# A change to a kernel

A Trainium2 kernel in raw Bass. Each change is traced through the code before it is run; then its result is given, and at the end why.

## The inputs

The reference program's inputs, by name, type and shape:

~~~text
x: float32 [3327, 256]
adj: float32 [3327, 3327]
L0_gnn_W: float32 [256, 256]
L0_gnn_We: float32 [8, 1]
L0_gnn_be: float32 [8]
L0_gnn_a_src: float32 [8, 32]
L0_gnn_a_dst: float32 [8, 32]
L0_gnn_Wr: float32 [256, 256]
L0_gnn_br: float32 [256]
L0_ffn_ln1_w: float32 [256]
L0_ffn_ln2_w: float32 [256]
L0_ffn_wq: float32 [256, 256]
L0_ffn_wk: float32 [128, 256]
L0_ffn_wv: float32 [128, 256]
L0_ffn_wo: float32 [256, 256]
L0_ffn_router_w: float32 [8, 256]
L0_ffn_w1: float32 [8, 682, 256]
L0_ffn_w2: float32 [8, 256, 682]
L0_ffn_w3: float32 [8, 682, 256]
~~~

## The kernel

This version passes the check below. Parts that the changes do not touch are left out, as marked.

~~~python
from contextlib import ExitStack
import numpy as np
import concourse.bass as bass
from concourse import mybir
F32 = mybir.dt.float32
F32R = mybir.dt.float32r
U32 = mybir.dt.uint32
I32 = mybir.dt.int32
ALU = mybir.AluOpType
ACT = mybir.ActivationFunctionType
AX_X = mybir.AxisListType.X
P = 128
N = 3327
NT = -(-N // P)
NP = NT * P
C = 256
KC = C // P
GH, GD = 8, 32
ROW = C + GH
Q4 = 4
QW = NP // Q4
# ... lines 22 to 28 stand in the diff
NQK = 6
QKV = (NQK + 2) * HD
SCALE = HD ** -0.5
EPS_RMS = 1e-6
NE = 8
HID = 682
HH = HID // 2
KH = -(-HID // P)
LIST = (2 * NP + NE * (P - 1)) // P + (2 * NP + NE * (P - 1)) // P % 2
ZW = LIST * C // 16
def zero(v):
    return isinstance(v, int) and v == 0
def tiles(eng, body):
    for b in range(2):
        body(0, b)
    with eng.Fori(1, NT // 2) as i:
        for b in range(2):
            body(i, b)
def fours(eng, body):
    for b in range(4):
        body(0, b)
    with eng.Fori(1, NT // 4) as i:
        for b in range(4):
            body(i, b)
    for b in range(NT % 4):
        body(NT // 4, b)
def rounds(eng, body, last=NT // 2):
    body(1)
    with eng.Fori(2, last) as i:
        body(i)
def spread(nc, link, stats, mean, diff, raw, var, done):
    m0, v0, m1, v1 = (stats[:, :, k] for k in (1, 2, 4, 5))
    link(nc.vector.tensor_tensor(mean, m0, m1, ALU.add))
    link(nc.vector.tensor_scalar(mean, mean, 0.5, None, ALU.mult))
    link(nc.vector.tensor_tensor(diff, m0, m1, ALU.subtract))
    link(nc.vector.scalar_tensor_tensor(diff, diff, 0.25, diff, ALU.mult, ALU.mult))
    link(nc.vector.tensor_tensor(raw, v0, v1, ALU.add))
    link(nc.vector.scalar_tensor_tensor(raw, raw, 1.0 / C, diff, ALU.mult, ALU.add))
    nc.vector.tensor_scalar(var, raw, EPS, None, ALU.add).then_inc(done, 1)
def table(nc, d, s):
    with ExitStack() as ctx:
        sb = lambda name, shape, dt=F32: ctx.enter_context(nc.sbuf_tensor(name, shape, dt))
        pb = lambda name: ctx.enter_context(nc.psum_tensor(name, [P, 512], F32))
        sem = lambda name: ctx.enter_context(nc.semaphore(name))
        wcat = sb("wcat", [P, KC, C + 2 * GH])
        wnat = sb("wnat", [P, KC, C])
        ablk = sb("ablk", [P, KC, 2 * GH])
        wrT = sb("wrT", [P, KC, C])
        br = sb("br", [P, C])
        be = sb("be", [P, GH])
        xn = [sb(f"xn{b}", [P, C]) for b in range(2)]
        xnT = [sb(f"xnT{b}", [P, KC, P]) for b in range(2)]
        hs = [sb(f"hs{b}", [P, ROW + GH]) for b in range(2)]
        stats = sb("stats", [P, NT, 6])
        mean, diff, var, rstd = (sb(n, [P, NT]) for n in ("mean", "diff", "var", "rstd"))
        psT = pb("psT")
        psH, psR = ([pb(f"ps{n}{b}") for b in range(2)] for n in "HR")
        psW = pb("psW")[:, 0:KC * 2 * GH].rearrange("p (k n) -> p k n", k=KC)
# ... lines 87 to 92 stand in the diff
        varred = sem("varred")
        rooted = sem("rooted")
        xn_ready = sem("xn_ready")
        xnT_ps = sem("xnT_ps")
        xnT_ready = sem("xnT_ready")
        proj = sem("proj")
        hs_ready = sem("hs_ready")
        based = sem("based")
        step = sem("step")
# ... lines 102 to 109 stand in the diff
            def store(i, b):
                sp.wait_ge(hs_ready, 2 * i + b + 1)
                sp.dma_start(d.table[bass.ds(i * (2 * P) + b * P, P), :], hs[b][:, 0:ROW]).then_inc(table_out[b], 16)
            tiles(sp, store)
            sp.wait_ge(based, NT)
            sp.dma_start(d.base[:, :].rearrange("(t p) c -> p t c", p=P), s.x1[:, :, :]).then_inc(s.base_out, 16)
            for b in range(2):
                sp.wait_ge(table_out[b], 16 * (NT // 2))
        @block.gpsimd
        def _(pool):
            for b in range(3):
                nc.gpsimd.memset(s.rows[b][:, :, :], 0.0)
        @block.scalar
        def _(act):
            for dst, src in ((wnat, d.w), (wcat[:, :, 0:C], d.wT), (wrT, d.wrT)):
                act.dma_start(dst[:, :, :], src[:, :].rearrange("(k p) n -> p k n", p=P)).then_inc(weights_in, 16)
            act.dma_start(ablk[:, :, :], d.ablk[:, :].rearrange("(k p) n -> p k n", p=P)).then_inc(weights_in, 16)
            act.dma_start(s.ident[:, :], d.ident[:, :]).then_inc(weights_in, 16)
            act.dma_start(be[:, :], d.be[:, :]).then_inc(small_in, 16)
            act.dma_start(br[:, :], d.br[:, :]).then_inc(small_in, 16)
            act.wait_ge(fold_ps, 1)
            act.wait_ge(weights_in, 80)
            nc.scalar.activation(wcat[:, :, C:C + 2 * GH], psW[:, :, :], ACT.Copy).then_inc(fold_sb, 1)
            act.wait_ge(varred, 1)
            nc.scalar.activation(var[:, :], var[:, :], ACT.Sqrt).then_inc(rooted, 1)
            def copy_x(t, b):
                act.wait_ge(xnT_ps, t + 1)
                if not zero(t) and not (b == 1 and isinstance(t, int)):
                    act.wait_ge(proj, t - 1)
                nc.scalar.activation(xnT[b][:, :, :].rearrange("p k n -> p (k n)"), psT[:, 0:C], ACT.Copy).then_inc(xnT_ready, 1)
            def copy_h(i, b):
                act.wait_ge(proj, 2 * i + b + 1)
                if not zero(i):
                    act.wait_ge(table_out[b], 16 * i)
                    act.wait_ge(based, 2 * i + b - 1)
                nc.scalar.activation(hs[b][:, :], psH[b][:, 0:ROW + GH], ACT.Copy).then_inc(hs_ready, 1)
            copy_x(0, 0)
            copy_x(1, 1)
            copy_h(0, 0)
            def both(i):
                copy_x(2 * i, 0)
                copy_h(i - 1, 1)
                copy_x(2 * i + 1, 1)
                copy_h(i, 0)
            rounds(act, both)
            copy_h(NT // 2 - 1, 1)
        @block.tensor
        def _(pe):
            pe.wait_ge(weights_in, 80)
            for k in range(KC):
                for o in range(KC):
                    last = nc.tensor.matmul(psW[:, k, :], wnat[:, o, k * P:(k + 1) * P], ablk[:, o, :],
                                            start=(o == 0), stop=(o == KC - 1), skip_group_check=True)
            last.then_inc(fold_ps, 1)
            pe.wait_ge(fold_sb, 1)
            def turn(t, b):
                pe.wait_ge(xn_ready, t + 1)
                if not zero(t):
                    pe.wait_ge(xnT_ready, t)
                for k in range(KC):
                    last = nc.tensor.transpose(psT[:, k * P:(k + 1) * P], xn[b][:, k * P:(k + 1) * P], s.ident[:, :])
                last.then_inc(xnT_ps, 1)
            def project(i, b):
                t = 2 * i + b
                pe.wait_ge(xnT_ready, t + 1)
                if not zero(i):
                    pe.wait_ge(hs_ready, t - 1)
                    pe.wait_ge(based, t - 1)
                for ps, w in ((psH[b], wcat), (psR[b], wrT)):
                    n = w.shape[2]
                    for k in range(KC):
                        last = nc.tensor.matmul(ps[:, 0:n], xnT[b][:, k, :], w[:, k, :], start=(k == 0), stop=(k == KC - 1))
                last.then_inc(proj, 1)
            turn(0, 0)
            turn(1, 1)
            project(0, 0)
            def both(i):
                turn(2 * i, 0)
                project(i - 1, 1)
                turn(2 * i + 1, 1)
                project(i, 0)
            rounds(pe, both)
            project(NT // 2 - 1, 1)
        @block.vector
        def _(dve):
            at = [0]
            def link(ins):
# ... lines 197 to 206 stand in the diff
            dve.wait_ge(rooted, 1)
            link(nc.vector.reciprocal(rstd[:, :], var[:, :]))
            dve.wait_ge(small_in, 32)
            def norm(t, b):
                if not (isinstance(t, int) and t < 2):
                    dve.wait_ge(xnT_ps, t - 1)
                nc.vector.tensor_scalar(xn[b][:, :], s.x1[:, t, :], mean[:, bass.ds(t, 1)], rstd[:, bass.ds(t, 1)],
                                        ALU.subtract, ALU.mult).then_inc(xn_ready, 1)
            def base(t, b):
                dve.wait_ge(xn_ready, t + 1)
                nc.vector.tensor_tensor(s.x1[:, t, :], s.x1[:, t, :], br[:, :], ALU.add).then_inc(step, 1)
                dve.wait_ge(step, at[0] + t + 1)
                dve.wait_ge(hs_ready, t + 1)
                nc.vector.tensor_tensor(s.x1[:, t, :], s.x1[:, t, :], psR[b][:, 0:C], ALU.add)
                nc.vector.tensor_tensor(s.ssrc[:, t, :], hs[b][:, ROW:ROW + GH], be[:, :], ALU.add).then_inc(based, 1)
            norm(0, 0)
            norm(1, 1)
            with dve.Fori(0, NT // 2 - 1) as i:
                for b in range(2):
                    norm(2 * i + b + 2, b)
                    base(2 * i + b, b)
            for b in range(2):
                base(NT - 2 + b, b)
def build_crowded(s):
    def crowded(eng):
        return eng.value_load(s.crowded[0:1, 0:1], min_val=0, max_val=1)
    return crowded
def entries(nc, d, s):
    with ExitStack() as ctx:
        sb = lambda name, shape, dt=F32: ctx.enter_context(nc.sbuf_tensor(name, shape, dt))
        sem = lambda name: ctx.enter_context(nc.semaphore(name))
        iota = sb("iota", [P, CAND])
        qoff = sb("qoff", [P, CAND])
        cval = sb("cval", [P, CAND])
        cval2 = sb("cval2", [P, CAND])
        cidx = sb("cidx", [P, CAND], U32)
        cidf = sb("cidf", [P, CAND])
        pos = sb("pos", [P, SLOTS], U32)
        posf = sb("posf", [P, SLOTS])
        pick = sb("pick", [P, SLOTS, CAND])
        idf = sb("idf", [P, SLOTS])
        gone = sb("gone", [P, SLOTS])
        over = sb("over", [P, NT, Q4 + 1])
        overm = sb("overm", [P, 1])
        overall = sb("overall", [P, 1])
        best = [sb(f"best{b}", [P, SLOTS]) for b in range(3)]
        cols = [sb(f"cols{b}", [P, SLOTS], U32) for b in range(3)]
        z = [sb(f"z{b}", [P, SLOTS, GH]) for b in range(3)]
        vw = sb("vw", [P, SLOTS, GH])
        low = sb("low", [P, SLOTS])
        top = sb("top", [P, GH])
        total = sb("total", [P, GH])
        psA = ctx.enter_context(nc.psum_tensor("psA", [P, 512], F32))
        consts_in = sem("econsts_in")
        searched = sem("searched")
        named = sem("named")
        turn = sem("turn")
        gathered = [sem(f"gathered{b}") for b in range(3)]
        scored = sem("scored")
        raised = sem("raised")
        weighted = sem("weighted")
        summed = sem("summed")
        added = sem("added1")
        search_step = sem("search_step")
        weigh_step = sem("weigh_step")
        tick = sem("search_tick")
        over_one = sem("over_one")
        over_all = sem("over_all")
        block = ctx.enter_context(nc.Block())
        def threes(eng, body):
            for b in range(3):
                body(0, b)
            with eng.Fori(1, NT // 3) as i:
                for b in range(3):
                    body(i, b)
            for b in range(NT % 3):
                body(NT // 3, b)
        @block.sync
        def _(sp):
            for dst, src in ((s.we, d.we), (iota, d.iota), (qoff, d.qoff)):
# ... lines 287 to 290 left out
            with sp.Fori(1, NT // 3) as i:
# ... lines 292 to 296 left out
        def _(pool):
            def gather(i, b):
                t = 3 * i + b
                if not zero(i):
                    pool.wait_ge(summed, t - 2)
                    pool.sem_inc(turn, 1)
                pool.wait_ge(named, t + 1)
                pool.sem_inc(turn, 1)
                for k in range(SLOTS):
                    pool.indirect_dma_start(s.rows[b][:, k, :], None, d.table[:, :],
                                            bass.IndirectOffsetOnAxis(cols[b][:, k:k + 1], 0),
                                            bounds_check=NP - 1, oob_is_err=False).then_inc(gathered[b], 16)
            threes(pool, gather)
            pool.wait_ge(over_one, 1)
            nc.gpsimd.partition_all_reduce(overall[:, :], overm[:, :], P, bass.bass_isa.ReduceOp.max).then_inc(over_all, 1)
# ... lines 312 to 327 left out
        def _(dve):
# ... lines 329 to 331 left out
            def step(i, b, search=True, weigh=True):
# ... lines 333 to 339 left out
                if search:
# ... lines 341 to 346 left out
                    dve.sem_inc(tick, 1)
# ... lines 348 to 350 left out
                    nc.vector.tensor_copy(over[:, t, 0:Q4], cval[:, :].rearrange("p (q e) -> p q e", e=8)[:, :, 7])
                    for q in range(Q4):
                        ins = nc.vector.max_index(cidx[:, 8 * q:8 * q + 8], cval[:, 8 * q:8 * q + 8], s.adj[b][:, q * QW:(q + 1) * QW])
                    ins.then_inc(searched, 1)
                    nc.vector.max(values[:, 0:8], cval[:, :]).then_inc(search_step, 1)
                if weigh:
                    zb = z[ob][:, :, :]
                    zh = zb.rearrange("p s h -> p h s")
                    each = lambda a: a.unsqueeze(1).to_broadcast([P, SLOTS, GH])
                    slot = lambda a: a.unsqueeze(2).to_broadcast([P, SLOTS, GH])
                    if not zero(o):
                        dve.wait_ge(weighted, o)
                    nc.vector.tensor_scalar(low[:, :], older[:, :], 0.0, LOW, ALU.is_le, ALU.mult)
                    nc.vector.tensor_tensor(vw[:, :, :], slot(older[:, :]), each(s.we[:, :]), ALU.mult).then_inc(weigh_step, 1)
                if search:
                    found(5)
                    nc.vector.tensor_scalar(gone[:, 0:8], values[:, 0:8], 0.0, FAR, ALU.is_le, ALU.mult)
                    nc.vector.match_replace(cval2[:, :], values[:, 0:8], cval[:, :], -3e38).then_inc(search_step, 1)
                    nc.vector.max_index(pos[:, 0:8], values[:, 0:8], cval[:, :]).then_inc(search_step, 1)
                if weigh:
                    dve.wait_ge(gathered[ob], 16 * SLOTS * (oi + 1))
                    nc.vector.tensor_tensor(zb, s.rows[ob][:, :, C:ROW], each(s.ssrc[:, bass.ds(o, 1), :].rearrange("p a h -> p (a h)")), ALU.add).then_inc(weigh_step, 1)
                if search:
                    found(7)
                    nc.vector.tensor_copy(posf[:, 0:8], pos[:, 0:8]).then_inc(search_step, 1)
                    nc.vector.max(values[:, 8:16], cval2[:, :]).then_inc(search_step, 1)
                if weigh:
                    weighed(2)
                    nc.vector.tensor_tensor(zb, zb, vw[:, :, :], ALU.add).then_inc(weigh_step, 1)
                if search:
                    found(9)
                    nc.vector.tensor_scalar(gone[:, 8:16], values[:, 8:16], 0.0, FAR, ALU.is_le, ALU.mult)
                    nc.vector.max_index(pos[:, 8:16], values[:, 8:16], cval2[:, :]).then_inc(search_step, 1)
                if weigh:
                    weighed(3)
                    nc.vector.scalar_tensor_tensor(zb, zb, 0.2, zb, ALU.mult, ALU.max).then_inc(weigh_step, 1)
                if search:
                    if zero(t):
                        dve.wait_ge(consts_in, 48)
                    found(10)
                    nc.vector.tensor_copy(posf[:, 8:16], pos[:, 8:16]).then_inc(search_step, 1)
                    nc.vector.tensor_tensor(cidf[:, :], cidx[:, :], qoff[:, :], ALU.add).then_inc(search_step, 1)
                if weigh:
                    weighed(4)
                    nc.vector.tensor_tensor(zb, zb, slot(low[:, :]), ALU.add).then_inc(weigh_step, 1)
                if search:
                    wide = [P, SLOTS, CAND]
                    found(12)
                    nc.vector.tensor_tensor(pick[:, :, :], iota[:, :].unsqueeze(1).to_broadcast(wide),
                                            posf[:, :].unsqueeze(2).to_broadcast(wide), ALU.is_equal).then_inc(search_step, 1)
                if weigh:
                    weighed(5)
                    nc.vector.tensor_reduce(top[:, :], zh, AX_X, ALU.max).then_inc(weigh_step, 1)
                if search:
                    found(13)
                    nc.vector.tensor_tensor(pick[:, :, :], pick[:, :, :], cidf[:, :].unsqueeze(1).to_broadcast(wide), ALU.mult).then_inc(search_step, 1)
                if weigh:
                    weighed(6)
                    nc.vector.tensor_tensor(zb, zb, each(top[:, :]), ALU.subtract).then_inc(scored, 1)
                if search:
                    found(14)
                    nc.vector.tensor_reduce(idf[:, :], pick[:, :, :], AX_X, ALU.add).then_inc(search_step, 1)
                if weigh:
                    dve.wait_ge(raised, o + 1)
                    nc.vector.tensor_reduce(total[:, :], zh, AX_X, ALU.add).then_inc(weigh_step, 1)
                if search:
                    found(15)
                    nc.vector.tensor_tensor(cols[b][:, :], idf[:, :], gone[:, :], ALU.add).then_inc(named, 1)
                    nc.vector.tensor_copy(over[:, t, Q4:Q4 + 1], values[:, SLOTS - 1:SLOTS])
                if weigh:
                    weighed(7)
                    nc.vector.reciprocal(total[:, :], total[:, :]).then_inc(weigh_step, 1)
                    weighed(8)
                    nc.vector.tensor_tensor(zb, zb, each(total[:, :]), ALU.mult).then_inc(weigh_step, 1)
                    h = s.rows[ob][:, :, 0:C].rearrange("p s (h d) -> p s h d", d=GD)
                    weighed(9)
                    nc.vector.tensor_tensor(h, h, zb.unsqueeze(3).to_broadcast([P, SLOTS, GH, GD]), ALU.mult).then_inc(weighted, 1)
            def add(t):
                dve.wait_ge(summed, t + 1)
                nc.vector.tensor_tensor(s.x1[:, t, :], s.x1[:, t, :], psA[:, 0:C], ALU.add).then_inc(added, 1)
# ... lines 431 to 441 stand in the diff
            step(1, 2)
            add(2)
            with dve.Fori(2, NT // 3) as i:
                for b in range(3):
                    step(i, b)
                    add(3 * i + b - 3)
            for t in range(NT // 3 * 3, NT + 2):
                step(t // 3, t % 3, search=t < NT)
                add(t - 3)
# ... lines 451 to 457 stand in the diff
        sem = lambda name: ctx.enter_context(nc.semaphore(name))
        row = sb("grow", [P, NP])
        rows = sb("grows", [P, 8, ROW])
        best = sb("gbest", [P, 8])
        found = sb("gfound", [P, 8], U32)
        foundf = sb("gfoundf", [P, 8])
        cols = sb("gcols", [P, 8], U32)
        low, there = sb("glow", [P, 8]), sb("gthere", [P, 8])
        z = sb("gz", [P, 9, GH])
        peak, newpeak, total, part = (sb(n, [P, GH]) for n in ("gpeak", "gnewpeak", "gtotal", "gpart"))
        acc, add = sb("gacc", [P, C]), sb("gadd", [P, C])
        row_in = sem("grow_in")
        base_in = sem("gbase_in")
        crowded = build_crowded(s)
        found_ready = sem("gfound_ready")
        tick = sem("gtick")
        ptick = sem("gptick")
        gathered = sem("ggathered")
        scored = sem("gscored")
        raised = sem("graised")
        tiled = sem("gtiled")
        step = sem("ggstep")
        block = ctx.enter_context(nc.Block())
        @block.sync
        def _(sp):
            with sp.If(crowded(sp) > 0):
                sp.dma_start(s.x1[:, :, :], d.base[:, :].rearrange("(t p) c -> p t c", p=P)).then_inc(base_in, 16)
                with sp.Fori(0, NT) as t:
                    sp.wait_ge(tiled, t + 1)
                    sp.dma_start(row[:, :], d.adj[bass.ds(t * P, P), :]).then_inc(row_in, 16)
        @block.gpsimd
        def _(pool):
            with pool.If(crowded(pool) > 0):
                with pool.Fori(0, NT * ROUNDS) as n:
                    pool.wait_ge(found_ready, n + 1)
                    pool.sem_inc(ptick, 1)
                    for k in range(8):
                        pool.indirect_dma_start(rows[:, k, :], None, d.table[:, :],
                                                bass.IndirectOffsetOnAxis(cols[:, k:k + 1], 0),
                                                bounds_check=NP - 1, oob_is_err=False).then_inc(gathered, 16)
        @block.scalar
        def _(act):
            with act.If(crowded(act) > 0):
                with act.Fori(0, NT * ROUNDS) as n:
                    act.wait_ge(scored, n + 1)
                    nc.scalar.activation(z[:, :, :], z[:, :, :], ACT.Exp).then_inc(raised, 1)
        @block.vector
        def _(dve):
            with dve.If(crowded(dve) > 0):
                nc.vector.memset(rows[:, :, :], 0.0).then_inc(tiled, 1)
                dve.wait_ge(base_in, 16)
                dve.sem_inc(tick, 1)
                PER, TILE = 24, 6
                with dve.Fori(0, NT) as t:
                    def link(k, ins):
                        ins.then_inc(step, 1)
                        dve.wait_ge(step, t * (PER * ROUNDS + TILE) + (PER * ROUNDS if k > 3 else 0) + k)
                    dve.wait_ge(tiled, t + 1)
                    link(1, nc.vector.memset(peak[:, :], LOW))
                    link(2, nc.vector.memset(total[:, :], 0.0))
                    link(3, nc.vector.memset(acc[:, :], 0.0))
                    dve.wait_ge(row_in, 16 * (t + 1))
                    dve.sem_inc(tick, 1)
                    with dve.Fori(0, ROUNDS) as r:
                        now = [0]
                        def chain(ins):
                            now[0] += 1
                            ins.then_inc(step, 1)
                            dve.wait_ge(step, t * (PER * ROUNDS + TILE) + 3 + PER * r + now[0])
                            dve.sem_inc(tick, 1)
                        n = t * ROUNDS + r
                        zs = z[:, 0:8, :]
                        zh = zs.rearrange("p s h -> p h s")
                        h = rows[:, :, 0:C]
                        each = lambda a: a.unsqueeze(1).to_broadcast([P, 8, GH])
                        slot = lambda a: a.unsqueeze(2).to_broadcast([P, 8, GH])
                        chain(nc.vector.max(best[:, :], row[:, :]))
                        chain(nc.vector.max_index(found[:, :], best[:, :], row[:, :]))
                        chain(nc.vector.match_replace(row[:, :], best[:, :], row[:, :], -3e38))
                        chain(nc.vector.tensor_scalar(low[:, :], best[:, :], 0.0, FAR, ALU.is_le, ALU.mult))
# ... lines 538 to 541 left out
                        chain(nc.vector.tensor_scalar(there[:, :], best[:, :], 0.0, None, ALU.is_gt))
# ... lines 543 to 568 left out
                    link(6, nc.vector.tensor_tensor(s.x1[:, t, :], s.x1[:, t, :], acc[:, :], ALU.add))
                    dve.sem_inc(tick, 1)
                    nc.vector.bn_stats(s.stats[:, t, :], s.x1[:, t, :]).then_inc(tiled, 1)
def qkv(nc, d, s):
    with ExitStack() as ctx:
        sb = lambda name, shape, dt=F32: ctx.enter_context(nc.sbuf_tensor(name, shape, dt))
        pb = lambda name: ctx.enter_context(nc.psum_tensor(name, [P, 512], F32))
        sem = lambda name: ctx.enter_context(nc.semaphore(name))
# ... lines 577 to 593 left out
        step = sem("qstep")
# ... lines 595 to 604 left out
        def lagged(eng, one, two, three):
# ... lines 606 to 617 left out
            with eng.Fori(2, NT // 2 - 1) as i:
# ... lines 619 to 626 left out
        def _(pool):
            with pool.Fori(0, NT) as t:
                at = bass.ds(t * P, P)
                pool.wait_ge(stored, t + 1)
                pool.sem_inc(s.turn, 1)
# ... lines 632 to 635 left out
                pool.sem_inc(s.turn, 1)
# ... lines 637 to 696 left out
        def _(dve):
            at = [0]
            def link(ins):
                at[0] += 1
                ins.then_inc(step, 1)
                dve.wait_ge(step, at[0])
            nc.vector.memset(s.v[:, :, :, HD:HD + 1], 1.0)
            spread(nc, link, s.stats, mean[:, :], diff[:, :], raw[:, :], var[:, :], varred)
# ... lines 705 to 714 left out
            def scale(t, b):
                nc.vector.tensor_scalar(s.x2[:, t, :], s.x1[:, t, :], mean[:, bass.ds(t, 1)], rstd[:, bass.ds(t, 1)],
# ... lines 717 to 722 left out
            def rope(i, b):
                t = 2 * i + b
                now = [0]
                def chain(ins, wait=True):
                    now[0] += 1
                    ins.then_inc(step, 1)
                    if wait:
                        dve.wait_ge(step, base + PER * t + now[0])
# ... lines 731 to 734 left out
                half = HD // 2
# ... lines 736 to 738 left out
                chain(nc.vector.tensor_tensor(cross[:, :, 0:half], src[:, :, half:HD], wide(sin[:, t, 0:half], half), ALU.mult), False)
                chain(nc.vector.tensor_tensor(cross[:, :, half:HD], src[:, :, 0:half], wide(sin[:, t, half:HD], half), ALU.mult))
# ... lines 741 to 750 left out
            with dve.Fori(1, NT // 2 - 1) as i:
# ... lines 752 to 754 left out
def attend(nc, d, s):
    with ExitStack() as ctx:
        sb = lambda name, shape, dt=F32: ctx.enter_context(nc.sbuf_tensor(name, shape, dt))
        pb = lambda name: ctx.enter_context(nc.psum_tensor(name, [P, 512], F32))
        sem = lambda name: ctx.enter_context(nc.semaphore(name))
# ... lines 760 to 803 left out
        turn = sem("aturn")
# ... lines 805 to 809 left out
        def whole(eng, body):
            body(0, 0)
            body(0, 1)
            with eng.Fori(1, PAIRS // 2 - 1) as i:
# ... lines 814 to 820 left out
        def others(eng, u, item, first=None):
            if not zero(u):
                (first or item)(1, 0, u)
            if not short(u, PAIRS) or u >= 2:
                with eng.Fori(1, u) as j:
# ... lines 826 to 837 left out
        def _(pool):
            def keys(n, pair):
                for a in range(4):
                    if not zero(n):
                        pool.wait_ge(s_ps[a], n)
                        pool.sem_inc(turn, 1)
                    nc.gpsimd.tensor_copy(kb[a][:, :], s.kT[a % 2][:, bass.ds(pair * W + a // 2 * P, P)]).then_inc(k_ready[a], 1)
            def queries(i, b):
                w = 2 * i + b
                for other, x in ((0, 0), (0, 1), (1, 0), (1, 1)):
                    if x == 0:
                        pool.wait_ge(high_ready, 4 * w + 2 * other + 2)
                        pool.sem_inc(turn, 1)
# ... lines 851 to 855 left out
                pool.sem_inc(turn, 1)
# ... lines 857 to 859 left out
            def pair_of_tiles(i, b):
                u, n = 2 * i + b, items(i, b)
                keys(n, u)
                if not short(u, 0):
                    for a in range(4):
                        pool.wait_ge(k_ready[a], n + 1)
                    pool.sem_inc(turn, 1)
# ... lines 867 to 1126 left out
def route(nc, d, s):
    with ExitStack() as ctx:
        sb = lambda name, shape, dt=F32: ctx.enter_context(nc.sbuf_tensor(name, shape, dt))
        pb = lambda name: ctx.enter_context(nc.psum_tensor(name, [P, 512], F32))
        sem = lambda name: ctx.enter_context(nc.semaphore(name))
        ln2 = sb("ln2", [P, C])
        routerT = sb("routerT", [P, KC, NE])
        before = sb("before", [P, P])
# ... lines 1135 to 1164 left out
        turn = sem("rturn")
        sent = [sem(f"sent{b}") for b in range(4)]
        step = sem("rstep")
        block = ctx.enter_context(nc.Block())
        def lagged(eng, one, two):
# ... lines 1170 to 1175 left out
            with eng.Fori(1, NT // 2 - 1) as i:
# ... lines 1177 to 1189 left out
        def _(pool):
            pool.wait_ge(placed, 1)
            def body(i, b):
                t = 4 * i + b
                pool.wait_ge(again, t + 1)
                pool.sem_inc(turn, 1)
# ... lines 1196 to 1239 left out
        def _(dve):
            at = [0]
            def link(ins):
                at[0] += 1
                ins.then_inc(step, 1)
                dve.wait_ge(step, at[0])
# ... lines 1246 to 1251 left out
            def normal(t, b, done):
                if done is flat_ready:
                    nc.vector.tensor_tensor(s.x1[:, t, :], s.x1[:, t, :], s.x2[:, t, :], ALU.add)
# ... lines 1255 to 1260 left out
            with dve.Fori(1, NT // 2) as i:
# ... lines 1262 to 1294 left out
            tt(filled[:, :, :], run[:, NT - 1, :].unsqueeze(2).to_broadcast([P, NE, NT]),
               m1[:, :].unsqueeze(1).to_broadcast([P, NE, NT]), ALU.is_gt)
# ... lines 1297 to 1307 left out
            dve.sem_inc(placed, 1)
# ... lines 1309 to 1317 left out
def experts(nc, d, s):
    with ExitStack() as ctx:
        sb = lambda name, shape, dt=F32: ctx.enter_context(nc.sbuf_tensor(name, shape, dt))
        pb = lambda name: ctx.enter_context(nc.psum_tensor(name, [P, 512], F32))
        sem = lambda name: ctx.enter_context(nc.semaphore(name))
# ... lines 1323 to 1332 left out
        x_in = [sem(f"ex_in{b}") for b in range(2)]
# ... lines 1334 to 1345 left out
        def pairs(eng, body):
            for b in range(2):
                body(b, b)
            with eng.Fori(1, LIST // 2) as i:
# ... lines 1350 to 1352 left out
        def _(sp):
            for b in range(2):
                sp.dma_start(xs[b][:, :], d.list_x[b * P:(b + 1) * P, :]).then_inc(x_in[b], 16)
            with sp.Fori(1, LIST // 2) as i:
                for b in range(2):
                    sp.wait_ge(x_ps, 2 * i + b - 1)
                    sp.dma_start(xs[b][:, :], d.list_x[bass.ds(i * (2 * P) + b * P, P), :]).then_inc(x_in[b], 16)
        @block.gpsimd
        def _(pool):
            def body(n, b):
                pool.wait_ge(y_ready, n + 1)
                pool.sem_inc(s.turn, 1)
# ... lines 1365 to 1369 left out
        def _(pe):
            pe.wait_ge(s.weights_in, 32 * NE)
            def turn_x(n, b, i):
                pe.wait_ge(x_in[b], 16 * (i + 1))
# ... lines 1374 to 1403 left out
                    last = nc.tensor.matmul(psY[:, 0:C], hT[:, k * P:(k + 1) * P],
                                            s.w2[:, bass.ds(e, 1), k, :].rearrange("p a n -> p (a n)"),
                                            start=(k == 0), stop=(k == KH - 1))
                last.then_inc(y_ps, 1)
            def expert(n):
                return pe.value_load(s.owner[0:1, bass.ds(n, 1)], min_val=0, max_val=NE - 1)
            turn_x(0, 0, 0)
            ups(0, expert(0))
            turn_x(1, 1, 0)
            turn_h(0)
            ups(1, expert(1))
            down(0, expert(0))
            with pe.Fori(1, LIST // 2) as i:
                for b in range(2):
                    n = 2 * i + b
                    turn_x(n, b, i)
                    turn_h(n - 1)
                    ups(n, expert(n))
                    down(n - 1, expert(n - 1))
            turn_h(LIST - 1)
            down(LIST - 1, expert(LIST - 1))
        @block.scalar
        def _(act):
            def body(n, b):
                act.wait_ge(x_ps, n + 1)
                if not zero(n):
                    act.wait_ge(up[1], n)
                nc.scalar.activation(xT[:, :], psT[:, 0:C], ACT.Copy).then_inc(x_ready, 1)
                if not zero(n):
                    copy_h(n - 1)
                for z in range(2):
                    act.wait_ge(up[z], n + 1)
                    if not zero(n):
                        act.wait_ge(h_ready[z], n)
                    nc.scalar.activation(gate[z][:, :], psA[z][:, 0:HH], ACT.Silu).then_inc(gated[z], 1)
            def copy_h(n):
                act.wait_ge(h_ps[0], n + 1)
                if not zero(n):
                    act.wait_ge(y_ps, n)
                nc.scalar.activation(hT[:, 0:T3], psH[0][:, 0:T3], ACT.Copy).then_inc(hT_ready[0], 1)
            pairs(act, body)
            copy_h(LIST - 1)
        @block.vector
        def _(dve):
            nc.vector.memset(h[:, HID:KH * P], 0.0)
            def copy_h(n):
                dve.wait_ge(h_ps[1], n + 1)
                if not zero(n):
                    dve.wait_ge(y_ps, n)
                nc.vector.tensor_copy(hT[:, T3:2 * T3], psH[1][:, 0:T3]).then_inc(hT_ready[1], 1)
            def copy_y(n, b, i):
                dve.wait_ge(y_ps, n + 1)
                if not zero(i):
                    dve.wait_ge(y_out[b], 16 * i)
                nc.vector.tensor_copy(ys[b][:, :], psY[:, 0:C]).then_inc(y_ready, 1)
            def hidden(n):
                for z in range(2):
                    dve.wait_ge(gated[z], n + 1)
                    if not zero(n):
                        dve.wait_ge(h_ps[1], n)
                    nc.vector.tensor_tensor(h[:, z * HH:(z + 1) * HH], gate[z][:, :], psB[z][:, 0:HH], ALU.mult).then_inc(h_ready[z], 1)
            hidden(0)
            copy_h(0)
            hidden(1)
            copy_y(0, 0, 0)
            def both(i):
                copy_h(2 * i - 1)
                hidden(2 * i)
                copy_y(2 * i - 1, 1, i - 1)
                copy_h(2 * i)
                hidden(2 * i + 1)
                copy_y(2 * i, 0, i)
            rounds(dve, both, LIST // 2)
            copy_h(LIST - 1)
            copy_y(LIST - 1, 1, LIST // 2 - 1)
def finish(nc, d, s):
    with ExitStack() as ctx:
        sb = lambda name, shape, dt=F32: ctx.enter_context(nc.sbuf_tensor(name, shape, dt))
        sem = lambda name: ctx.enter_context(nc.semaphore(name))
        got = [[sb(f"got{b}{k}", [P, C]) for k in range(2)] for b in range(4)]
        where = [sb(f"fwhere{b}", [P, 2], U32) for b in range(4)]
        out = [sb(f"out{b}", [P, C]) for b in range(4)]
        named = sem("fnamed")
        turn = sem("fturn")
        fetched = [sem(f"fetched{b}") for b in range(4)]
        added = sem("added")
        ready = sem("fready")
        out_sent = [sem(f"out_sent{b}") for b in range(4)]
        block = ctx.enter_context(nc.Block())
        @block.gpsimd
        def _(pool):
            def body(i, b):
                t = 4 * i + b
                if not zero(i):
                    pool.wait_ge(ready, t - 3)
                    pool.sem_inc(turn, 1)
                pool.wait_ge(named, t + 1)
                pool.sem_inc(turn, 1)
                for k in range(2):
                    pool.indirect_dma_start(got[b][k][:, :], None, d.list_y[:, :],
                                            bass.IndirectOffsetOnAxis(where[b][:, k:k + 1], 0),
                                            bounds_check=LIST * P - 1, oob_is_err=False).then_inc(fetched[b], 16)
            fours(pool, body)
        @block.scalar
        def _(act):
            def body(i, b):
                if not zero(i):
                    act.wait_ge(fetched[b], 32 * i)
                nc.scalar.activation(where[b][:, :], s.where[:, 4 * i + b, :], ACT.Copy).then_inc(named, 1)
            fours(act, body)
        @block.vector
        def _(dve):
            def body(i, b):
                t = 4 * i + b
                dve.wait_ge(fetched[b], 32 * (i + 1))
                if not zero(i):
                    dve.wait_ge(out_sent[b], 16 * i)
                nc.vector.scalar_tensor_tensor(got[b][0][:, :], got[b][0][:, :], s.share[:, t, 0:1], s.x1[:, t, :],
                                               ALU.mult, ALU.add).then_inc(added, 1)
                dve.wait_ge(added, t + 1)
                nc.vector.scalar_tensor_tensor(out[b][:, :], got[b][1][:, :], s.share[:, t, 1:2], got[b][0][:, :],
                                               ALU.mult, ALU.add).then_inc(ready, 1)
            fours(dve, body)
        @block.sync
        def _(sp):
            def body(i, b):
                t = 4 * i + b
                sp.wait_ge(ready, t + 1)
                sp.dma_start(d.out[bass.ds(i * (4 * P) + b * P, P), :], out[b][:, :]).then_inc(out_sent[b], 16)
            fours(sp, body)
            for b in range(4):
                sp.wait_ge(out_sent[b], 16 * (NT // 4 + (b < NT % 4)))
class Named:
    pass
def build(nc, d):
    with ExitStack() as ctx:
        sb = lambda name, shape, dt=F32: ctx.enter_context(nc.sbuf_tensor(name, shape, dt))
        s = Named()
        s.ident = sb("ident", [P, P])
        s.x1 = sb("x1", [P, NT, C])
        s.stats = sb("rowstats", [P, NT, 6])
        s.squares = sb("squares", [P, NT])
        s.where = sb("where", [P, NT, 2], U32)
        s.share = sb("share", [P, NT, 2])
        s.owner = sb("owners", [P, LIST], I32)
        s.weights_in = ctx.enter_context(nc.semaphore("expert_weights_in"))
        s.turn = ctx.enter_context(nc.semaphore("store_turn"))
        s.crowded = sb("crowded", [P, 1], I32)
        with ExitStack() as inner:
            sbi = lambda name, shape, dt=F32: inner.enter_context(nc.sbuf_tensor(name, shape, dt))
            s.rows = [sbi(f"rows{b}", [P, SLOTS, ROW]) for b in range(3)]
            s.base_out = ctx.enter_context(nc.semaphore("base_out"))
            s.adj = [sbi(f"adj{b}", [P, NP]) for b in range(3)]
            s.adj_in = [ctx.enter_context(nc.semaphore(f"adj_in{b}")) for b in range(3)]
            s.ssrc = sbi("ssrc", [P, NT, GH])
            s.we = sbi("we", [P, GH])
            table(nc, d, s)
            entries(nc, d, s)
            general(nc, d, s)
        s.x2 = sb("x2", [P, NT, C])
        with ExitStack() as inner:
            sbi = lambda name, shape, dt=F32: inner.enter_context(nc.sbuf_tensor(name, shape, dt))
            s.qT = sbi("qT", [P, 2, NP])
            s.kT = [sbi(f"kT{x}", [P, NP], F32R) for x in range(2)]
            s.v = sbi("v", [P, NT, 2, HD + 1])
            qkv(nc, d, s)
            attend(nc, d, s)
        s.w13 = sb("w13", [P, NE, KC, 2 * HID])
        s.w2 = sb("w2", [P, NE, KH, C])
        route(nc, d, s)
        experts(nc, d, s)
        finish(nc, d, s)
def kernel(x, adj, **w):
    import concourse.bacc as bacc
    from concourse.bass_utils import run_bass_kernel_spmd
    w = {k[3:]: np.asarray(v) for k, v in w.items()}
    x, adj = np.asarray(x), np.asarray(adj)
    xp = np.zeros((NP, C), np.float32)
    xp[:N] = x
    ap = np.zeros((NP, NP), np.float32)
    ap[:N, :N] = adj
    ap[np.arange(N, NP), np.arange(N, NP)] = 1.0
# ... lines 1586 to 1602 left out
    freq = np.outer(np.arange(NP, dtype=np.float32), 1.0 / 10000.0 ** (np.arange(0, HD, 2, dtype=np.float32) / HD))
# ... lines 1604 to 1620 left out
    d.table = nc.dram_tensor("table", (NP, ROW), F32, kind="Internal").ap()
    d.base = nc.dram_tensor("base", (NP, C), F32, kind="Internal").ap()
    d.list_x = nc.dram_tensor("list_x", (LIST * P, C), F32, kind="Internal").ap()
    d.list_y = nc.dram_tensor("list_y", (LIST * P, C), F32, kind="Internal").ap()
    d.out = nc.dram_tensor("out", (NP, C), F32, kind="ExternalOutput").ap()
# ... lines 1626 to 1628 left out
~~~

## The check

Each version is built for the chip and then run in the instruction-level simulator with its race detector on. The run must end, and the outputs must be finite and agree with the reference within bounds. A version can fail by a data race, a semaphore race, a deadlock, NaN or inf, wrong values, a read of memory that it has not written, or a refusal by the build. The simulator fills memory that was never written with NaN and refuses most reads of bytes that still belong to an earlier tile.

## Change 1, to the kernel above

~~~diff
--- before.py
+++ after.py
@@ -22,7 +22,7 @@
 SLOTS = 16
 CAND = Q4 * 8
 EPS = 1e-5
-ROUNDS = NP // 8
+ROUNDS = 2
 FAR = float(2 ** 20)
 LOW = -1e30
 HD = 64
@@ -87,6 +87,7 @@
         weights_in = sem("weights_in")
         small_in = sem("small_in")
         x_in = sem("x_in")
+        tick = sem("table_tick")
         table_out = [sem(f"table_out{b}") for b in range(2)]
         fold_ps = sem("fold_ps")
         fold_sb = sem("fold_sb")
@@ -102,8 +103,9 @@
         block = ctx.enter_context(nc.Block())
         @block.sync
         def _(sp):
-            sp.dma_start(s.x1[:, 0:2, :], d.x[0:2 * P, :].rearrange("(t p) c -> p t c", p=P)).then_inc(x_in, 16)
-            sp.dma_start(s.x1[:, 2:NT, :], d.x[2 * P:NP, :].rearrange("(t p) c -> p t c", p=P)).then_inc(x_in, 16)
+            for half in range(2):
+                t = half * NT // 2
+                sp.dma_start(s.x1[:, t:t + NT // 2, :], d.x[t * P:(t + NT // 2) * P, :].rearrange("(t p) c -> p t c", p=P)).then_inc(x_in, 16)
             sp.wait_ge(x_in, 32)
             for b in range(3):
                 sp.dma_start(s.adj[b][:, :], d.adj[b * P:(b + 1) * P, :]).then_inc(s.adj_in[b], 16)
@@ -197,10 +199,11 @@
                 at[0] += 1
                 ins.then_inc(step, 1)
                 dve.wait_ge(step, at[0])
-            dve.wait_ge(x_in, 32)
-            with dve.Fori(0, NT // 2) as i:
-                for b in range(2):
-                    nc.vector.bn_stats(stats[:, 2 * i + b, :], s.x1[:, 2 * i + b, :]).then_inc(step, 1)
+            for half in range(2):
+                dve.wait_ge(x_in, 16 * (half + 1))
+                dve.sem_inc(tick, 1)
+                for t in range(half * NT // 2, (half + 1) * NT // 2):
+                    nc.vector.bn_stats(stats[:, t, :], s.x1[:, t, :]).then_inc(step, 1)
             at[0] += NT
             dve.wait_ge(step, at[0])
             spread(nc, link, stats, mean[:, :], diff[:, :], var[:, :], var[:, :], varred)
@@ -431,11 +434,12 @@
                 dve.wait_ge(added, t + 2)
                 dve.sem_inc(tick, 1)
                 nc.vector.bn_stats(s.stats[:, t, :], s.x1[:, t, :])
-            dve.wait_ge(s.base_out, 16)
             step(0, 0, weigh=False)
             step(0, 1, weigh=False)
             step(0, 2)
             step(1, 0)
+            dve.wait_ge(s.base_out, 16)
+            dve.sem_inc(tick, 1)
             add(0)
             step(1, 1)
             add(1)
@@ -451,7 +455,7 @@
             nc.vector.tensor_reduce(overm[:, :], over[:, :, :].rearrange("p t q -> p (t q)"), AX_X, ALU.max).then_inc(over_one, 1)
             add(NT - 1)
             dve.wait_ge(over_all, 1)
-            nc.vector.tensor_scalar(s.crowded[:, :], overall[:, :], 0.0, None, ALU.is_gt)
+            nc.vector.tensor_scalar(s.crowded[:, :], overall[:, :], -9.0, None, ALU.is_gt)
 def general(nc, d, s):
     with ExitStack() as ctx:
         sb = lambda name, shape, dt=F32: ctx.enter_context(nc.sbuf_tensor(name, shape, dt))
~~~

### Trace

1. The diff, hunk by hunk.
   - Constants: `ROUNDS` goes from `NP // 8` to 2. It is used only in `general`, for loop bounds and wait targets.
   - `table`: a new semaphore `tick` ("table_tick").
   - `table`, sync queue: the two loads of `s.x1` are split at tile 13 instead of tile 2. Both still increment `x_in`.
   - `table`, Vector: one wait of 32 on `x_in` becomes waits of 16 and 32, each followed by `dve.sem_inc(tick, 1)`. The `bn_stats` loop is unrolled.
   - `entries`, Vector: `dve.wait_ge(s.base_out, 16)` moves from before `step(0, 0, weigh=False)` to before `add(0)`, followed by a `sem_inc` on `tick`.
   - `entries`, end: the threshold for `s.crowded` goes from 0.0 to -9.0.

2. Sizes. N = 3327 gives NT = 26 and NP = 3328, so NT // 2 = 13. `t = half * NT // 2` gives 0 and then 26 // 2 = 13. The slices are `0:13` and `13:26`, with DRAM rows 0:1664 and 1664:3328. Together they cover all of `s.x1` exactly once. Each side has 128 partitions and 13 tiles of 256 columns, so the shapes agree.

3. `bn_stats` counts. The two Python ranges are 0..12 and 13..25, giving 26 instructions, each with one increment of `step`. Then `at[0] += NT` makes 26 and the wait for 26 needs all of them. `spread` continues from 27. `base` waits on `at[0] + t + 1` as before. `stats[:, t, :]` is written in full before `spread` reads it. The counts close.

4. The new waits on `x_in`. Does `dve.wait_ge(x_in, 16)` on the first trip prove that tiles 0 to 12 have landed? The writer is `sp.dma_start(s.x1[:, t:t + NT // 2, :], ...).then_inc(x_in, 16)`, issued twice in a Python loop with nothing between the two. The sync queue has no wait until `sp.wait_ge(x_in, 32)`, which follows both, so both transfers are in flight on one semaphore that starts at 0.

5. The Trainium skill's page on DMA says that each of the engines a transfer uses posts its own +1, and that with two DMAs in flight on one semaphore a wait for the first can pass on the second's early completions. It advises one semaphore per transfer in flight. Here 16 can be 16 increments of the first load, or for example 13 of the first and 3 of the second. In the second case some partitions of tiles 0 to 12 are still unwritten when `bn_stats(stats[:, 0, :], s.x1[:, 0, :])` reads them.

6. Does the same sync queue order the two loads? The same page says completion is not FIFO per issuing engine and that nothing orders DMAs across the 16 engines. The first load therefore need not reach all 16 increments before the second starts to increment. Before the change the only target was 32, the sum of both, which no mixture could meet early. The target of 16 is thus a wait that different increments can meet. The suspicion is followed to a fault.

7. Does `dve.sem_inc(tick, 1)` help? It increments a semaphore of its own that no printed line of `table` waits on. It follows the wait on the same queue and adds no edge between the loads. The second wait, 32, is sound: it needs every increment of both.

8. The other loads of the kernel, for contrast. `small_in` is waited at 32 and `weights_in` at 80, both full totals. `table_out` has one semaphore per buffer, and the next store to buffer b waits behind `hs_ready`, which waits on `table_out[b]`. `row_in` has one load in flight, since the next waits on `tiled`. None of these takes a partial count while two transfers are open.

9. The moved `base_out` wait. What does it protect? The DMA `sp.dma_start(d.base..., s.x1[:, :, :])` reads `s.x1`, and `table` ends with waits on `table_out` only. The first printed write of `s.x1` in `entries` is in `add`: `nc.vector.tensor_tensor(s.x1[:, t, :], s.x1[:, t, :], psA[:, 0:C], ALU.add)`. The printed lines of `step` write `cval`, `over`, `z`, `vw`, `s.rows` and similar, never `s.x1`. The wait stands before `add(0)` on the same Vector queue, and `base_out` has one transfer, so 16 is its full count. The move closes on that line.

10. The threshold. `overall` is the maximum of `over`, whose columns are copies of top values of `s.adj`. The host builds the adjacency from zeros with ones on the padded diagonal, plus the input; with nonnegative entries the maximum exceeds -9, and `s.crowded` becomes 1. The `is_gt` output is 0 or 1, inside `value_load`'s bounds. The `general` branch is therefore forced on.

11. `general` with ROUNDS = 2. Per tile the step count is PER·ROUNDS + TILE = 48 + 6 = 54. Tile 0: links 1 to 3 wait for 1, 2, 3; round 0 chains from 4, round 1 from 28; `link(6, ...)` waits 48 + 6 = 54. Tile 1 starts at 54 + 1, and tile 25 ends at 26·54 = 1404. The pool and scalar loops make `NT * ROUNDS` = 52 trips, matching `n = t * ROUNDS + r` with last value 51. The middle lines are left out, so the count of 24 cannot be recounted, but it does not depend on ROUNDS.

12. Values in that branch. Two rounds take 16 entries per row. Rows within that number lose nothing; a row with more neighbours would be cut short. The input's degree is not printed. `s.x1` is restored from `d.base` and `base_in` reaches its full 16 before use, while `tiled` orders each row load after the previous tile. No certain fault shows here.

13. Weighing. The partial wait on `x_in` comes first in the run, and the unordered pair of loads exists on every schedule, whether or not stale bytes are actually read. Its direct form is a wait that increments of two transfers can meet; the possible early read of `s.x1` is its consequence. Cut-off neighbours would appear later and depend on the input. The forecast is a semaphore race on `x_in`; the remaining doubt is whether the detector treats two loads of one queue as ordered.

Verdict before the run: it fails with a semaphore race (chance of passing: 24 in 100).

### Result

The version failed with a semaphore race.

~~~text
SemaphoreRace: DVE (I-267) waits for semaphore $108 x_in >= 16, which can be met by SP (I-52) (incremented it to 16) and also by SP (I-53) (incremented it to 32): on hardware the wait may pass after either.
~~~

## Trying a fix

Steps 4 to 6 found this fault. The message's I-52 and I-53 are the two SP loads of `s.x1`, and I-267 is the Vector wait for 16 on their shared `x_in`. Each load needs a semaphore of its own, which keeps the split at tile 13 and the early start.

~~~diff
--- before.py
+++ after.py
@@ -87,5 +87,5 @@
         weights_in = sem("weights_in")
         small_in = sem("small_in")
-        x_in = sem("x_in")
+        x_in = [sem(f"x_in{half}") for half in range(2)]
         tick = sem("table_tick")
         table_out = [sem(f"table_out{b}") for b in range(2)]
@@ -106,6 +106,7 @@
             for half in range(2):
                 t = half * NT // 2
-                sp.dma_start(s.x1[:, t:t + NT // 2, :], d.x[t * P:(t + NT // 2) * P, :].rearrange("(t p) c -> p t c", p=P)).then_inc(x_in, 16)
-            sp.wait_ge(x_in, 32)
+                sp.dma_start(s.x1[:, t:t + NT // 2, :], d.x[t * P:(t + NT // 2) * P, :].rearrange("(t p) c -> p t c", p=P)).then_inc(x_in[half], 16)
+            for half in range(2):
+                sp.wait_ge(x_in[half], 16)
             for b in range(3):
                 sp.dma_start(s.adj[b][:, :], d.adj[b * P:(b + 1) * P, :]).then_inc(s.adj_in[b], 16)
@@ -201,5 +202,5 @@
                 dve.wait_ge(step, at[0])
             for half in range(2):
-                dve.wait_ge(x_in, 16 * (half + 1))
+                dve.wait_ge(x_in[half], 16)
                 dve.sem_inc(tick, 1)
                 for t in range(half * NT // 2, (half + 1) * NT // 2):
~~~

Each semaphore now has one load and a target of 16, its full count, so no other transfer can meet the wait. The sync queue still waits for both loads before it issues the adjacency loads. One more semaphore is needed, which is a small cost out of 256. The larger risk is the `general` branch, now forced on with two rounds: its left-out lines, or a row with more than 16 neighbours, may show a fault that the race hid. Chance of passing: 77 in 100.

The patched version stopped with an error in the simulator.

~~~text
RuntimeError: Attempt to update semaphore #123 out_sent2 but uncleared and last updated by step
~~~

### A second try, on top of the first

The race on `x_in` is gone and another fault, hidden until now, shows: semaphore numbers run out. `step` is the name `table` alone prints. The first message put `x_in` at #108; counting on through the declarations, with the second `x_in`, puts `step` of `table` at #123. So `out_sent2` of `finish` was given that number again while it still held its old count. `step` is declared last and so released first, and `out_sent2` has one semaphore behind it, `out_sent3`. Two names too many fit this: `table_tick` from the change and the second `x_in` from the first patch. The kernel before the change likely used every number. A repair has to save two in `table`. No line waits on `tick`. `fold_sb` and `rooted` are each raised once by the Scalar queue, in that order, so one semaphore can count both.

~~~diff
--- before.py
+++ after.py
@@ -88,10 +88,8 @@
         small_in = sem("small_in")
         x_in = [sem(f"x_in{half}") for half in range(2)]
-        tick = sem("table_tick")
         table_out = [sem(f"table_out{b}") for b in range(2)]
         fold_ps = sem("fold_ps")
         fold_sb = sem("fold_sb")
         varred = sem("varred")
-        rooted = sem("rooted")
         xn_ready = sem("xn_ready")
         xnT_ps = sem("xnT_ps")
@@ -135,5 +133,5 @@
             nc.scalar.activation(wcat[:, :, C:C + 2 * GH], psW[:, :, :], ACT.Copy).then_inc(fold_sb, 1)
             act.wait_ge(varred, 1)
-            nc.scalar.activation(var[:, :], var[:, :], ACT.Sqrt).then_inc(rooted, 1)
+            nc.scalar.activation(var[:, :], var[:, :], ACT.Sqrt).then_inc(fold_sb, 1)
             def copy_x(t, b):
                 act.wait_ge(xnT_ps, t + 1)
@@ -203,5 +201,4 @@
             for half in range(2):
                 dve.wait_ge(x_in[half], 16)
-                dve.sem_inc(tick, 1)
                 for t in range(half * NT // 2, (half + 1) * NT // 2):
                     nc.vector.bn_stats(stats[:, t, :], s.x1[:, t, :]).then_inc(step, 1)
@@ -209,5 +206,5 @@
             dve.wait_ge(step, at[0])
             spread(nc, link, stats, mean[:, :], diff[:, :], var[:, :], var[:, :], varred)
-            dve.wait_ge(rooted, 1)
+            dve.wait_ge(fold_sb, 2)
             link(nc.vector.reciprocal(rstd[:, :], var[:, :]))
             dve.wait_ge(small_in, 32)
~~~

Two names fewer bring `table` back to the count it had before the change, so `finish` should again get unused numbers. The Tensor wait for 1 on `fold_sb` is met by the first Scalar increment, and the second follows it on the same queue. The Vector wait for 2 needs both. The last run reached `finish`, so `general` ended. Doubt remains over the bare waits on `x_in`, the inferred reuse of numbers, and the final values. Chance of passing: 80 in 100.

The patched version passed the check.

The pass confirms that a semaphore per load cures the race, and that saving two numbers in `table` also removes the reuse. That the original used every number stays a guess at left-out declarations. The first try's "a small cost out of 256" was false: by the second try's count, that semaphore and `table_tick` made two names too many. The second try's "A repair has to save two in `table`" was too strict: numbers saved in another block could serve as well. Counting two events on `fold_sb` adds no order on the Scalar queue. The patched version was not run on a chip.

## Why change 1 failed

A wait for at least a count that is less than the full total of the transfers in flight on the semaphore proves a transfer only if no other transfer in flight can supply any part of that count. The rule comes from the first message and from the Trainium skill's DMA page: completion is not FIFO per issuing engine, and two transfers in flight on one semaphore can fill a partial count. Before the change the only target was 32, the sum of both loads.

The second rule comes from the second message: a semaphore number must not be handed on while it still holds an earlier count. Added names therefore count against the numbers left for the whole kernel, also in blocks that the change does not touch.

Results of the failing version on a chip could be wrong: `bn_stats` on tiles 0 to 12 may read `s.x1` before the first load has landed. The skill page reports stale reads of this kind on trn2; for this kernel it was not tried.

The trace in hindsight. The forecast was right, and steps 4 to 6 decided it. Step 5's mixture of 13 and 3 is one way to reach 16; either load's own 16 is the plainer one.

Step 8 holds: `act.wait_ge(weights_in, 80)` counts all five loads, and the stores on `table_out[0]` and `table_out[1]` have separate semaphores with one store in flight on each.

Step 7 found that `tick` orders nothing between the loads. What the trace did not ask is what the name costs: it takes a semaphore number, and with the second `x_in` the numbers were too few.

Step 11's 24 per round and step 12's input degree rest on left-out lines or inputs. The patched version passed with the lowered threshold and `ROUNDS` at 2, so neither brings a fault in this check; on other inputs a row with more neighbours could still be cut short. The result settles step 13's doubt: for this wait the checker does not order the increments of the two loads of one queue.

To carry over. When a change splits a full-count wait on a semaphore shared by several DMA loads into partial waits, check whether another load in flight can supply part of the smaller count; if so, give each load its own semaphore, or issue the later load only after a wait for the earlier one's full count. Then count the semaphores of the whole kernel, since a new one may force a number to be reused before it is cleared.
